# A change to a kernel

A Trainium2 kernel in raw Bass. Each change is traced through the code before it is run; then its result is given, and at the end why.

## The inputs

From the reference program:

~~~python
kernel_name = 'mk_rec_standalone_d1_rec_r8_21c91a'
~~~

The reference program's inputs, by name, type and shape:

~~~text
r_dense: float32 [512, 13]
r_sparse_idx: int32 [512, 26]
L0_rec_emb_tables: float32 [26, 12500, 64]
L0_rec_dw1: float32 [13, 64]
L0_rec_db1: float32 [64]
L0_rec_dw2: float32 [64, 64]
L0_rec_db2: float32 [64]
L0_rec_ow1: float32 [2079, 512]
L0_rec_ob1: float32 [512]
L0_rec_ow2: float32 [512, 256]
L0_rec_ob2: float32 [256]
L0_rec_ow3: float32 [256, 128]
L0_rec_ob3: float32 [128]
L0_rec_ow4: float32 [128, 1]
L0_rec_ob4: float32 [1]
~~~

## The kernel

This version passes the check below.

~~~python
from contextlib import ExitStack
import concourse.bass as bass
from concourse import mybir
B = 512
NF = 26
V = 12500
D = 64
ND = 13
NE = NF + 1
H1, H2, H3 = 512, 256, 128
P = 128
TILES = B // P
FIELD_CHUNKS = NF // 2
QUAD = 32
QUAD_COLS = [(1, 7), (7, 13), (13, 20), (20, 27)]
SLOTS = 7
ONES_ROW = NE
CHUNKS = FIELD_CHUNKS + SLOTS
W_GROUP = 4
W_GROUPS = CHUNKS // W_GROUP
W_RING = 3
FREE_AT = {0: 4, 8: 8, 16: 12, 24: 13}
HALF = P // 2
GRPS = HALF // 4
DENSE_X, DENSE_W1, DENSE_W2, DENSE_B1, DENSE_B2 = 0, B, B + D, B + 2 * D, B + 2 * D + 1
DENSE_COLS = B + 2 * D + 2
IDENT, OW2, OW3 = 0, P, P + 4 * H2
OW4 = OW3 + 2 * H3
OB2, OB3, OB4 = OW4 + 1, OW4 + 3, OW4 + 4
SMALL_COLS = OW4 + 5
F32 = mybir.dt.float32
F32R = mybir.dt.float32r
I32 = mybir.dt.int32
ACT = mybir.ActivationFunctionType
ALU = mybir.AluOpType
def build(nc, idx, tables, dense_pack, small_pack, w1, out):
    with ExitStack() as ctx:
        def sb(name, shape, dt=F32):
            return ctx.enter_context(nc.sbuf_tensor(name, shape, dt))
        def ps(name, shape):
            return ctx.enter_context(nc.psum_tensor(name, shape, F32))
        def sem(name):
            return ctx.enter_context(nc.semaphore(name))
        idx_raw = sb("idx_raw", [P, TILES, NF], I32)
        idx_wrap = sb("idx_wrap", [P, TILES, NF], I32)
        idx_pos = sb("idx_pos", [P, TILES, NF], I32)
        idx_lim = sb("idx_lim", [P, TILES, NF], I32)
        table_base = sb("table_base", [P, TILES, NF], I32)
        rows = sb("rows", [P, TILES, NF], I32)
        tile_rows = sb("tile_rows", [P, 2, NF], I32)
        gathered = sb("gathered", [P, NF, D])
        dense_sb = sb("dense_sb", [D, DENSE_COLS])
        small = sb("small", [P, SMALL_COLS])
        dense_h = sb("dense_h", [D, B])
        dense_emb = sb("dense_emb", [D, B])
        w_raw = sb("w_raw", [P, W_RING, W_GROUP, H1])
        w_hi = sb("w_hi", [P, CHUNKS, H1], F32R)
        w_lo = sb("w_lo", [P, CHUNKS, H1], F32R)
        emb = sb("emb", [P, NE, P])
        x_hi = sb("x_hi", [P, FIELD_CHUNKS, P], F32R)
        x_lo = sb("x_lo", [P, FIELD_CHUNKS, P], F32R)
        pairs = sb("pairs", [P, SLOTS, P])
        p_hi = sb("p_hi", [P, SLOTS, P], F32R)
        p_lo = sb("p_lo", [P, SLOTS, P], F32R)
        z1 = sb("z1", [P, H1])
        z1t = sb("z1t", [P, H1 // P, P])
        z2t = sb("z2t", [P, H2 // P, P])
        z3t = sb("z3t", [P, P])
        y = sb("y", [1, B])
        ident = small[:, IDENT:IDENT + P]
        ow2 = small[:, OW2:OW2 + 4 * H2].rearrange("p (k n) -> p k n", k=4)
        ow3 = small[:, OW3:OW3 + 2 * H3].rearrange("p (k n) -> p k n", k=2)
        ow4 = small[:, OW4:OW4 + 1]
        turned = [ps(f"turned{i}", [P, 4 * P]) for i in range(2)]
        acc = ps("acc", [P, H1])
        inter = [ps(f"inter{i}", [P, 512]) for i in range(2)]
        bank_a, bank_b, bank_c = (ps(f"bank_{x}", [P, 512]) for x in "abc")
        dense_mm1, dense_mm2 = bank_a[0:D, :], bank_b[0:D, :]
        z1_turned = [bank_a[:, 0:2 * P], bank_b[:, 0:2 * P]]
        z2_ps = [bank_c[:, 0:P], bank_a[:, 0:P]]
        z3_ps = bank_b[:, 0:P]
        y_ps = bank_c[0:1, 0:P]
        idx_in = sem("idx_in")
        base_made = sem("base_made")
        idx_step = sem("idx_step")
        rows_ready = sem("rows_ready")
        rows_copied = sem("rows_copied")
        dense_in = sem("dense_in")
        small_in = sem("small_in")
        w_in = [sem(f"w_in{i}") for i in range(W_RING)]
        w_hi_done = sem("w_hi_done")
        w_lo_done = sem("w_lo_done")
        dense_mm = sem("dense_mm")
        dense_act = sem("dense_act")
        ones_set = sem("ones_set")
        chunk_in = [sem(f"chunk_in{c}") for c in range(FIELD_CHUNKS)]
        chunk_free = sem("chunk_free")
        hi_done = sem("hi_done")
        raw_done = sem("raw_done")
        pool_went_on = sem("pool_went_on")
        pe_went_on = sem("pe_went_on")
        lo_done = sem("lo_done")
        dense_placed = sem("dense_placed")
        inter_done = sem("inter_done")
        moved_act = sem("moved_act")
        moved_dve = sem("moved_dve")
        p_hi_done = sem("p_hi_done")
        p_lo_done = sem("p_lo_done")
        acc_done = sem("acc_done")
        z1_done = sem("z1_done")
        z1_turn = sem("z1_turn")
        z1t_done = sem("z1t_done")
        z2_mm = sem("z2_mm")
        z2_act = sem("z2_act")
        z2_dve = sem("z2_dve")
        z3_mm = sem("z3_mm")
        z3_act = sem("z3_act")
        y_mm = sem("y_mm")
        y_done = sem("y_done")
        y_out = sem("y_out")
        block = ctx.enter_context(nc.Block())
        def moved(k, j, q):
            lo, hi = QUAD_COLS[q]
            src = inter[k][QUAD * j:QUAD * j + NE, 0:GRPS * NF].rearrange("p (n g) -> p n g", g=NF)
            dst = pairs[QUAD * q:QUAD * q + NE, 0:hi - lo, HALF * k:HALF * (k + 1)]
            return src[:, :, lo - 1:hi - 1], dst.rearrange("p s (n j) -> p n s j", j=4)[:, :, :, j]
        SPLIT_SLOTS = [(0, 4), (4, SLOTS)]
        @block.sync
        def _(sp):
            sp.dma_start(idx_raw[:], idx).then_inc(idx_in, 16)
            for g in range(W_GROUPS):
                if g >= W_RING:
                    sp.wait_ge(w_lo_done, g - W_RING + 1)
                sp.dma_start(w_raw[:, g % W_RING], w1[:, g * W_GROUP:(g + 1) * W_GROUP, :]) \
                  .then_inc(w_in[g % W_RING], 16)
            sp.wait_ge(y_done, TILES)
            sp.dma_start(out, y[:]).then_inc(y_out, 16)
            sp.wait_ge(y_out, 16)
        @block.gpsimd
        def _(pool):
            nc.gpsimd.iota(table_base[:], pattern=[[0, TILES], [V, NF]], base=0,
                           channel_multiplier=0).then_inc(base_made, 1)
            pool.wait_ge(rows_ready, 1)
            with pool.Fori(0, TILES // 2) as pair:
                for half in range(2):
                    t = pair * 2 + half
                    nc.gpsimd.tensor_copy(tile_rows[:, half, :], rows[:, bass.ds(t, 1), :]) \
                      .then_inc(rows_copied, 1)
                    pool.wait_ge(rows_copied, t + 1)
                    for s in range(NF):
                        c = s // 2
                        if s in FREE_AT:
                            pool.wait_ge(chunk_free, t * FIELD_CHUNKS + FREE_AT[s])
                            pool.sem_inc(pool_went_on, 1)
                        pool.indirect_dma_start(
                            out=gathered[:, s, :], out_offset=None, in_=tables,
                            in_offset=bass.IndirectOffsetOnAxis(ap=tile_rows[:, half, s:s + 1], axis=0),
                        ).then_inc(chunk_in[c], 16)
        @block.tensor
        def _(pe):
            pe.sem_inc(chunk_free, FIELD_CHUNKS)
            pe.wait_ge(dense_in, 16)
            nc.tensor.matmul(dense_mm1, dense_sb[0:ND, DENSE_W1:DENSE_W1 + D],
                             dense_sb[0:ND, DENSE_X:DENSE_X + B], start=True, stop=True).then_inc(dense_mm, 1)
            pe.wait_ge(dense_act, 1)
            nc.tensor.matmul(dense_mm2, dense_sb[:, DENSE_W2:DENSE_W2 + D],
                             dense_h[:], start=True, stop=True).then_inc(dense_mm, 1)
            pe.wait_ge(small_in, 16)
            def product(hi, lo, chunk, first=False, last=False):
                nc.tensor.matmul(acc[:], hi, w_hi[:, chunk, :], start=first, stop=False)
                nc.tensor.matmul(acc[:], hi, w_lo[:, chunk, :], start=False, stop=False)
                return nc.tensor.matmul(acc[:], lo, w_hi[:, chunk, :], start=False, stop=last)
            with pe.Fori(0, TILES) as t:
                def field_product(c):
                    if c % W_GROUP == 0:
                        pe.wait_ge(w_lo_done, c // W_GROUP + 1)
                    pe.wait_ge(lo_done, t * FIELD_CHUNKS + c + 1)
                    product(x_hi[:, c, :], x_lo[:, c, :], c, first=(c == 0))
                for c in range(FIELD_CHUNKS):
                    bank = turned[c % 2]
                    pe.wait_ge(chunk_in[c], t * 32 + 32)
                    if c >= 2:
                        pe.wait_ge(raw_done, t * NF + 2 * (c - 1))
                    nc.tensor.transpose(bank[:, 0:P], gathered[:, 2 * c:2 * c + 2, :]
                                        .rearrange("p f d -> p (f d)"), ident)
                    nc.tensor.transpose(bank[0:D, P:2 * P], gathered[:, 2 * c + 1, :], ident) \
                      .then_inc(chunk_free, 1)
                    if c:
                        field_product(c - 1)
                field_product(FIELD_CHUNKS - 1)
                pe.wait_ge(raw_done, (t + 1) * NF)
                pe.wait_ge(dense_placed, t + 1)
                pe.sem_inc(pe_went_on, 1)
                for b in range(P):
                    k, j, n = b // HALF, b % 4, b % HALF // 4
                    mm = nc.tensor.matmul(inter[k][QUAD * j:QUAD * j + NE, n * NF:(n + 1) * NF],
                                          emb[0:D, :, b], emb[0:D, 1:NE, b], start=True, stop=True)
                    if b % HALF == HALF - 1:
                        mm.then_inc(inter_done, 1)
                for n, (lo, hi) in enumerate(SPLIT_SLOTS):
                    pe.wait_ge(p_lo_done, t * 2 + n + 1)
                    if n == 0:
                        pe.wait_ge(w_lo_done, W_GROUPS)
                    for s in range(lo, hi):
                        mm = product(p_hi[:, s, :], p_lo[:, s, :], FIELD_CHUNKS + s, last=(s == SLOTS - 1))
                mm.then_inc(acc_done, 1)
                for k in range(H1 // P):
                    if k % 2 == 0:
                        pe.wait_ge(z1_done, t * 2 + k // 2 + 1)
                    mm = nc.tensor.transpose(z1_turned[k // 2][:, k % 2 * P:(k % 2 + 1) * P],
                                             z1[:, k * P:(k + 1) * P], ident)
                    if k % 2:
                        mm.then_inc(z1_turn, 1)
                for m in range(H2 // P):
                    for k in range(H1 // P):
                        if m == 0 and k % 2 == 0:
                            pe.wait_ge(z1t_done, t * 2 + k // 2 + 1)
                        mm = nc.tensor.matmul(z2_ps[m], ow2[:, k, m * P:(m + 1) * P],
                                              z1t[:, k, :], start=(k == 0), stop=(k == H1 // P - 1))
                    mm.then_inc(z2_mm, 1)
                pe.wait_ge(z2_act, t + 1)
                nc.tensor.matmul(z3_ps, ow3[:, 0, :], z2t[:, 0, :], start=True, stop=False)
                pe.wait_ge(z2_dve, t + 1)
                nc.tensor.matmul(z3_ps, ow3[:, 1, :], z2t[:, 1, :], start=False, stop=True) \
                  .then_inc(z3_mm, 1)
                pe.wait_ge(z3_act, t + 1)
                nc.tensor.matmul(y_ps, ow4, z3t[:], start=True, stop=True).then_inc(y_mm, 1)
        @block.scalar
        def _(act):
            act.dma_start(dense_sb[:], dense_pack).then_inc(dense_in, 16)
            act.dma_start(small[:], small_pack).then_inc(small_in, 16)
            act.wait_ge(dense_mm, 1)
            nc.scalar.activation(dense_h[:], dense_mm1, ACT.Relu,
                                 bias=dense_sb[:, DENSE_B1:DENSE_B1 + 1]).then_inc(dense_act, 1)
            act.wait_ge(dense_mm, 2)
            nc.scalar.activation(dense_emb[:], dense_mm2, ACT.Relu,
                                 bias=dense_sb[:, DENSE_B2:DENSE_B2 + 1]).then_inc(dense_act, 1)
            for g in range(W_GROUPS):
                act.wait_ge(w_in[g % W_RING], 16 * (g // W_RING + 1))
                nc.scalar.activation(w_hi[:, g * W_GROUP:(g + 1) * W_GROUP, :], w_raw[:, g % W_RING],
                                     ACT.Copy).then_inc(w_hi_done, 1)
            act.wait_ge(small_in, 16)
            with act.Fori(0, TILES) as t:
                for c in range(FIELD_CHUNKS):
                    bank = turned[c % 2]
                    act.wait_ge(chunk_free, t * FIELD_CHUNKS + FIELD_CHUNKS + c + 1)
                    nc.scalar.activation(emb[:, 1 + 2 * c, :], bank[:, 0:P], ACT.Copy).then_inc(raw_done, 1)
                    nc.scalar.activation(emb[0:D, 2 + 2 * c, :], bank[0:D, P:2 * P], ACT.Copy).then_inc(raw_done, 1)
                for k in range(2):
                    act.wait_ge(inter_done, t * 2 + k + 1)
                    for j in range(2):
                        for q in range(4):
                            src, dst = moved(k, j, q)
                            last = nc.scalar.activation(dst, src, ACT.Copy)
                    last.then_inc(moved_act, 1)
                act.wait_ge(moved_act, t * 2 + 2)
                act.wait_ge(moved_dve, t * 2 + 2)
                for lo, hi in SPLIT_SLOTS:
                    nc.scalar.activation(p_hi[:, lo:hi, :], pairs[:, lo:hi, :], ACT.Copy).then_inc(p_hi_done, 1)
                act.wait_ge(acc_done, t + 1)
                for k in range(2):
                    half = slice(k * H1 // 2, (k + 1) * H1 // 2)
                    nc.scalar.activation(z1[:, half], acc[:, half], ACT.Relu).then_inc(z1_done, 1)
                act.wait_ge(z2_mm, t * 2 + 1)
                nc.scalar.activation(z2t[:, 0, :], z2_ps[0], ACT.Relu,
                                     bias=small[:, OB2:OB2 + 1]).then_inc(z2_act, 1)
                act.wait_ge(z3_mm, t + 1)
                nc.scalar.activation(z3t[:], z3_ps, ACT.Relu,
                                     bias=small[:, OB3:OB3 + 1]).then_inc(z3_act, 1)
        @block.vector
        def _(dve):
            dve.wait_ge(idx_in, 16)
            nc.vector.tensor_scalar(idx_wrap[:], idx_raw[:], 0, V, ALU.is_lt, ALU.mult).then_inc(idx_step, 1)
            dve.wait_ge(idx_step, 1)
            nc.vector.tensor_tensor(idx_pos[:], idx_raw[:], idx_wrap[:], ALU.add).then_inc(idx_step, 1)
            dve.wait_ge(idx_step, 2)
            nc.vector.tensor_scalar(idx_lim[:], idx_pos[:], 0, V - 1, ALU.max, ALU.min).then_inc(idx_step, 1)
            dve.wait_ge(idx_step, 3)
            dve.wait_ge(base_made, 1)
            nc.vector.tensor_tensor(rows[:], idx_lim[:], table_base[:], ALU.add).then_inc(rows_ready, 1)
            nc.vector.memset(pairs[:], 1.0).then_inc(ones_set, 1)
            for g in range(W_GROUPS):
                dve.wait_ge(w_hi_done, g + 1)
                part = slice(g * W_GROUP, (g + 1) * W_GROUP)
                nc.vector.tensor_tensor(w_lo[:, part, :], w_raw[:, g % W_RING], w_hi[:, part, :],
                                        ALU.subtract).then_inc(w_lo_done, 1)
            dve.wait_ge(dense_act, 2)
            dve.wait_ge(ones_set, 1)
            dve.wait_ge(small_in, 16)
            with dve.Fori(0, TILES) as t:
                tile = bass.ds(t * P, P)
                nc.vector.tensor_copy(emb[0:D, 0, :], dense_emb[:, tile])
                nc.vector.tensor_copy(pairs[0:D, SLOTS - 1, :], dense_emb[:, tile]).then_inc(dense_placed, 1)
                for c in range(FIELD_CHUNKS):
                    dve.wait_ge(raw_done, t * NF + 2 * c + 1)
                    nc.vector.tensor_copy(x_hi[:, c, :], emb[:, 1 + 2 * c, :]).then_inc(hi_done, 1)
                    dve.wait_ge(hi_done, t * FIELD_CHUNKS + c + 1)
                    nc.vector.tensor_tensor(x_lo[:, c, :], emb[:, 1 + 2 * c, :], x_hi[:, c, :],
                                            ALU.subtract).then_inc(lo_done, 1)
                for k in range(2):
                    dve.wait_ge(inter_done, t * 2 + k + 1)
                    for j in range(2, 4):
                        for q in range(4):
                            src, dst = moved(k, j, q)
                            last = nc.vector.tensor_copy(dst, src)
                    last.then_inc(moved_dve, 1)
                for n, (lo, hi) in enumerate(SPLIT_SLOTS):
                    dve.wait_ge(p_hi_done, t * 2 + n + 1)
                    nc.vector.tensor_tensor(p_lo[:, lo:hi, :], pairs[:, lo:hi, :], p_hi[:, lo:hi, :],
                                            ALU.subtract).then_inc(p_lo_done, 1)
                for k in range(2):
                    dve.wait_ge(z1_turn, t * 2 + k + 1)
                    nc.vector.tensor_copy(z1t[:, 2 * k:2 * k + 2, :],
                                          z1_turned[k].rearrange("p (k b) -> p k b", k=2)).then_inc(z1t_done, 1)
                dve.wait_ge(z2_mm, t * 2 + 2)
                nc.vector.tensor_scalar(z2t[:, 1, :], z2_ps[1], small[:, OB2 + 1:OB2 + 2], 0.0,
                                        ALU.add, ALU.max).then_inc(z2_dve, 1)
                dve.wait_ge(y_mm, t + 1)
                nc.vector.tensor_scalar(y[:, tile], y_ps, small[0:1, OB4:OB4 + 1], None,
                                        ALU.add).then_inc(y_done, 1)
def lay_out(inputs):
    import numpy as np
    def given(name):
        return np.asarray(inputs[name])
    ow1 = given("L0_rec_ow1")
    w1 = np.zeros((P, CHUNKS, H1), ow1.dtype)
    fields = ow1[D:NE * D].reshape(FIELD_CHUNKS, P, H1)
    w1[:, 0:FIELD_CHUNKS] = fields.transpose(1, 0, 2)
    for q, (lo, hi) in enumerate(QUAD_COLS):
        for g in range(lo, hi):
            for f in range(g):
                pair = NE * D + f * NE - f * (f + 1) // 2 + g - f - 1
                w1[QUAD * q + f, FIELD_CHUNKS + g - lo] = ow1[pair]
    w1[0:D, CHUNKS - 1] = ow1[0:D]
    w1[ONES_ROW, FIELD_CHUNKS] = given("L0_rec_ob1")
    dense_pack = np.zeros((D, DENSE_COLS), ow1.dtype)
    dense_pack[0:ND, DENSE_X:DENSE_X + B] = given("r_dense").T
    dense_pack[0:ND, DENSE_W1:DENSE_W1 + D] = given("L0_rec_dw1")
    dense_pack[:, DENSE_W2:DENSE_W2 + D] = given("L0_rec_dw2")
    dense_pack[:, DENSE_B1] = given("L0_rec_db1")
    dense_pack[:, DENSE_B2] = given("L0_rec_db2")
    small = np.zeros((P, SMALL_COLS), ow1.dtype)
    small[:, IDENT:IDENT + P] = np.eye(P, dtype=ow1.dtype)
    small[:, OW2:OW2 + 4 * H2] = given("L0_rec_ow2").reshape(4, P, H2).transpose(1, 0, 2).reshape(P, -1)
    small[:, OW3:OW3 + 2 * H3] = given("L0_rec_ow3").reshape(2, P, H3).transpose(1, 0, 2).reshape(P, -1)
    small[:, OW4:OW4 + 1] = given("L0_rec_ow4")
    small[:, OB2:OB2 + 2] = given("L0_rec_ob2").reshape(2, P).T
    small[:, OB3] = given("L0_rec_ob3")
    small[0, OB4] = given("L0_rec_ob4")[0]
    idx = given("r_sparse_idx").reshape(TILES, P, NF).transpose(1, 0, 2)
    return {
        "idx": np.ascontiguousarray(idx),
        "tables": given("L0_rec_emb_tables").reshape(NF * V, D),
        "dense_pack": dense_pack,
        "small_pack": small,
        "w1": w1,
    }
def kernel(**inputs):
    import concourse.bacc as bacc
    from concourse.bass_utils import run_bass_kernel_spmd
    nc = bacc.Bacc("TRN2", target_bir_lowering=False, num_devices=1)
    arrays = lay_out(inputs)
    args = [nc.dram_tensor(name, a.shape, mybir.dt.from_np(a.dtype), kind="ExternalInput").ap()
            for name, a in arrays.items()]
    out = nc.dram_tensor("out", (1, B), F32, kind="ExternalOutput").ap()
    build(nc, *args, out)
    got = run_bass_kernel_spmd(nc, [arrays], core_ids=[0])
    return got.results[0]["out"].reshape(B, 1)
~~~

## The check

Each version is built for the chip and then run in the instruction-level simulator with its race detector on. The run must end, and the outputs must be finite and agree with the reference within bounds. A version can fail by a data race, a semaphore race, a deadlock, NaN or inf, wrong values, a read of memory that it has not written, or a refusal by the build. The simulator fills memory that was never written with NaN and refuses most reads of bytes that still belong to an earlier tile. The race detector takes semaphore waits and drains, with what follows from them, as order. Queue order serves between TensorE's matmuls and transposes, except in the row-tile case below; on another engine it does not order a compute instruction's write after an earlier compute instruction's read, whatever the distance. It also counts as data races, when nothing orders them, two engines on one PSUM bank and 32-partition quadrant, reads included; two matmuls from different row tiles of one tiling mode into one bank and quadrant; and two Pool instructions in which different Q7 cores both read or both write the same 16 partitions, the cores being counted from each operand's start partition. A wait on an engine's compute instruction covers its earlier compute instructions. Most reads of SBUF or PSUM bytes last written under another tensor's name are refused, padding included.

## Change 1, to the kernel above

~~~diff
--- before.py
+++ after.py
@@ -12,9 +12,16 @@
 TILES = B // P
 FIELD_CHUNKS = NF // 2
 QUAD = 32
-QUAD_COLS = [(1, 7), (7, 13), (13, 20), (20, 27)]
 SLOTS = 7
-ONES_ROW = NE
+EARLY_CHUNKS = 8
+EARLY = 2 * EARLY_CHUNKS // 4
+QUAD_SLOTS = [6, 6, 7, 7]
+PLACES = 4 * SLOTS
+DENSE_PLACE = SLOTS - 1
+IDLE_PLACE = 2 * SLOTS - 1
+SPARSE_PLACES = ([SLOTS * q + s for q in range(4) for s in range(EARLY)]
+                 + [SLOTS * q + s for q in range(4) for s in range(EARLY, QUAD_SLOTS[q])])
+ONES_ROW = PLACES
 CHUNKS = FIELD_CHUNKS + SLOTS
 W_GROUP = 4
 W_GROUPS = CHUNKS // W_GROUP
@@ -22,6 +29,8 @@
 FREE_AT = {0: 4, 8: 8, 16: 12, 24: 13}
 HALF = P // 2
 GRPS = HALF // 4
+AHEAD = 5
+FIRST, LAST = 0, TILES - 1
 DENSE_X, DENSE_W1, DENSE_W2, DENSE_B1, DENSE_B2 = 0, B, B + D, B + 2 * D, B + 2 * D + 1
 DENSE_COLS = B + 2 * D + 2
 IDENT, OW2, OW3 = 0, P, P + 4 * H2
@@ -56,7 +65,7 @@
         w_raw = sb("w_raw", [P, W_RING, W_GROUP, H1])
         w_hi = sb("w_hi", [P, CHUNKS, H1], F32R)
         w_lo = sb("w_lo", [P, CHUNKS, H1], F32R)
-        emb = sb("emb", [P, NE, P])
+        emb = sb("emb", [P, PLACES, P])
         x_hi = sb("x_hi", [P, FIELD_CHUNKS, P], F32R)
         x_lo = sb("x_lo", [P, FIELD_CHUNKS, P], F32R)
         pairs = sb("pairs", [P, SLOTS, P])
@@ -74,12 +83,12 @@
         turned = [ps(f"turned{i}", [P, 4 * P]) for i in range(2)]
         acc = ps("acc", [P, H1])
         inter = [ps(f"inter{i}", [P, 512]) for i in range(2)]
-        bank_a, bank_b, bank_c = (ps(f"bank_{x}", [P, 512]) for x in "abc")
+        bank_a, bank_b = (ps(f"bank_{x}", [P, 512]) for x in "ab")
         dense_mm1, dense_mm2 = bank_a[0:D, :], bank_b[0:D, :]
         z1_turned = [bank_a[:, 0:2 * P], bank_b[:, 0:2 * P]]
-        z2_ps = [bank_c[:, 0:P], bank_a[:, 0:P]]
-        z3_ps = bank_b[:, 0:P]
-        y_ps = bank_c[0:1, 0:P]
+        z2_ps = [bank_a[:, 0:P], bank_b[:, 0:P]]
+        z3_ps = bank_a[:, 0:P]
+        y_ps = bank_b[0:1, 0:P]
         idx_in = sem("idx_in")
         base_made = sem("base_made")
         idx_step = sem("idx_step")
@@ -119,12 +128,19 @@
         y_done = sem("y_done")
         y_out = sem("y_out")
         block = ctx.enter_context(nc.Block())
-        def moved(k, j, q):
-            lo, hi = QUAD_COLS[q]
-            src = inter[k][QUAD * j:QUAD * j + NE, 0:GRPS * NF].rearrange("p (n g) -> p n g", g=NF)
-            dst = pairs[QUAD * q:QUAD * q + NE, 0:hi - lo, HALF * k:HALF * (k + 1)]
-            return src[:, :, lo - 1:hi - 1], dst.rearrange("p s (n j) -> p n s j", j=4)[:, :, :, j]
-        SPLIT_SLOTS = [(0, 4), (4, SLOTS)]
+        SPLIT_SLOTS = [(0, EARLY), (EARLY, SLOTS)]
+        def place(s):
+            return SPARSE_PLACES[s]
+        def move(copy, k, quads, lo, hi):
+            for j in quads:
+                for q in range(4):
+                    top = min(hi, QUAD_SLOTS[q])
+                    src = inter[k][QUAD * j:QUAD * j + PLACES, 0:GRPS * PLACES] \
+                        .rearrange("p (n g) -> p n g", g=PLACES)[:, :, SLOTS * q + lo:SLOTS * q + top]
+                    dst = pairs[QUAD * q:QUAD * q + PLACES, lo:top, HALF * k:HALF * (k + 1)] \
+                        .rearrange("p s (n j) -> p n s j", j=4)[:, :, :, j]
+                    last = copy(dst, src)
+            return last
         @block.sync
         def _(sp):
             sp.dma_start(idx_raw[:], idx).then_inc(idx_in, 16)
@@ -170,40 +186,42 @@
                 nc.tensor.matmul(acc[:], hi, w_hi[:, chunk, :], start=first, stop=False)
                 nc.tensor.matmul(acc[:], hi, w_lo[:, chunk, :], start=False, stop=False)
                 return nc.tensor.matmul(acc[:], lo, w_hi[:, chunk, :], start=False, stop=last)
-            with pe.Fori(0, TILES) as t:
-                def field_product(c):
-                    if c % W_GROUP == 0:
-                        pe.wait_ge(w_lo_done, c // W_GROUP + 1)
-                    pe.wait_ge(lo_done, t * FIELD_CHUNKS + c + 1)
-                    product(x_hi[:, c, :], x_lo[:, c, :], c, first=(c == 0))
-                for c in range(FIELD_CHUNKS):
-                    bank = turned[c % 2]
-                    pe.wait_ge(chunk_in[c], t * 32 + 32)
-                    if c >= 2:
-                        pe.wait_ge(raw_done, t * NF + 2 * (c - 1))
-                    nc.tensor.transpose(bank[:, 0:P], gathered[:, 2 * c:2 * c + 2, :]
-                                        .rearrange("p f d -> p (f d)"), ident)
-                    nc.tensor.transpose(bank[0:D, P:2 * P], gathered[:, 2 * c + 1, :], ident) \
-                      .then_inc(chunk_free, 1)
-                    if c:
-                        field_product(c - 1)
-                field_product(FIELD_CHUNKS - 1)
-                pe.wait_ge(raw_done, (t + 1) * NF)
+            def turn(t, c):
+                bank = turned[c % 2]
+                pe.wait_ge(chunk_in[c], t * 32 + 32)
+                if c >= 2:
+                    pe.wait_ge(raw_done, t * NF + 2 * (c - 1))
+                nc.tensor.transpose(bank[:, 0:P], gathered[:, 2 * c:2 * c + 2, :]
+                                    .rearrange("p f d -> p (f d)"), ident)
+                nc.tensor.transpose(bank[0:D, P:2 * P], gathered[:, 2 * c + 1, :], ident) \
+                  .then_inc(chunk_free, 1)
+            def field_product(t, c):
+                if c % W_GROUP == 0:
+                    pe.wait_ge(w_lo_done, c // W_GROUP + 1)
+                pe.wait_ge(lo_done, t * FIELD_CHUNKS + c + 1)
+                product(x_hi[:, c, :], x_lo[:, c, :], c, first=(c == 0))
+            def interactions(t, chunks, lo, hi):
+                pe.wait_ge(raw_done, t * NF + 2 * chunks)
                 pe.wait_ge(dense_placed, t + 1)
                 pe.sem_inc(pe_went_on, 1)
                 for b in range(P):
                     k, j, n = b // HALF, b % 4, b % HALF // 4
-                    mm = nc.tensor.matmul(inter[k][QUAD * j:QUAD * j + NE, n * NF:(n + 1) * NF],
-                                          emb[0:D, :, b], emb[0:D, 1:NE, b], start=True, stop=True)
+                    to = inter[k][QUAD * j:QUAD * j + PLACES, n * PLACES:(n + 1) * PLACES]
+                    of = emb[0:D, :, b]
+                    if hi - lo < SLOTS:
+                        to = to.rearrange("p (q s) -> p q s", q=4)[:, :, lo:hi]
+                        of = of.rearrange("p (q s) -> p q s", q=4)[:, :, lo:hi]
+                    mm = nc.tensor.matmul(to, emb[0:D, :, b], of, start=True, stop=True)
                     if b % HALF == HALF - 1:
                         mm.then_inc(inter_done, 1)
-                for n, (lo, hi) in enumerate(SPLIT_SLOTS):
-                    pe.wait_ge(p_lo_done, t * 2 + n + 1)
-                    if n == 0:
-                        pe.wait_ge(w_lo_done, W_GROUPS)
-                    for s in range(lo, hi):
-                        mm = product(p_hi[:, s, :], p_lo[:, s, :], FIELD_CHUNKS + s, last=(s == SLOTS - 1))
-                mm.then_inc(acc_done, 1)
+            def pair_product(t, part):
+                pe.wait_ge(p_lo_done, t * 2 + part + 1)
+                pe.wait_ge(w_lo_done, W_GROUPS)
+                for s in range(*SPLIT_SLOTS[part]):
+                    mm = product(p_hi[:, s, :], p_lo[:, s, :], FIELD_CHUNKS + s, last=(s == SLOTS - 1))
+                if part:
+                    mm.then_inc(acc_done, 1)
+            def z1_to_features(t):
                 for k in range(H1 // P):
                     if k % 2 == 0:
                         pe.wait_ge(z1_done, t * 2 + k // 2 + 1)
@@ -211,6 +229,7 @@
                                              z1[:, k * P:(k + 1) * P], ident)
                     if k % 2:
                         mm.then_inc(z1_turn, 1)
+            def layer2(t):
                 for m in range(H2 // P):
                     for k in range(H1 // P):
                         if m == 0 and k % 2 == 0:
@@ -218,13 +237,62 @@
                         mm = nc.tensor.matmul(z2_ps[m], ow2[:, k, m * P:(m + 1) * P],
                                               z1t[:, k, :], start=(k == 0), stop=(k == H1 // P - 1))
                     mm.then_inc(z2_mm, 1)
+            def layer3(t):
                 pe.wait_ge(z2_act, t + 1)
                 nc.tensor.matmul(z3_ps, ow3[:, 0, :], z2t[:, 0, :], start=True, stop=False)
                 pe.wait_ge(z2_dve, t + 1)
                 nc.tensor.matmul(z3_ps, ow3[:, 1, :], z2t[:, 1, :], start=False, stop=True) \
                   .then_inc(z3_mm, 1)
+            def layer4(t):
                 pe.wait_ge(z3_act, t + 1)
                 nc.tensor.matmul(y_ps, ow4, z3t[:], start=True, stop=True).then_inc(y_mm, 1)
+            for c in range(AHEAD):
+                turn(0, c)
+                if c:
+                    field_product(0, c - 1)
+            field_product(0, AHEAD - 1)
+            with pe.Fori(0, LAST) as t:
+                for c in range(AHEAD, FIELD_CHUNKS):
+                    turn(t, c)
+                    if c > AHEAD:
+                        field_product(t, c - 1)
+                field_product(t, FIELD_CHUNKS - 1)
+                interactions(t, FIELD_CHUNKS, 0, SLOTS)
+                turn(t + 1, 0)
+                turn(t + 1, 1)
+                pair_product(t, 0)
+                turn(t + 1, 2)
+                pair_product(t, 1)
+                turn(t + 1, 3)
+                z1_to_features(t)
+                field_product(t + 1, 0)
+                turn(t + 1, 4)
+                field_product(t + 1, 1)
+                layer2(t)
+                field_product(t + 1, 2)
+                layer3(t)
+                field_product(t + 1, 3)
+                layer4(t)
+                field_product(t + 1, 4)
+            for c in range(AHEAD, EARLY_CHUNKS):
+                turn(LAST, c)
+                if c > AHEAD:
+                    field_product(LAST, c - 1)
+            field_product(LAST, EARLY_CHUNKS - 1)
+            interactions(LAST, EARLY_CHUNKS, 0, EARLY)
+            for c in range(EARLY_CHUNKS, FIELD_CHUNKS):
+                turn(LAST, c)
+                if c > EARLY_CHUNKS:
+                    field_product(LAST, c - 1)
+                if c == EARLY_CHUNKS + 1:
+                    pair_product(LAST, 0)
+            interactions(LAST, FIELD_CHUNKS, EARLY, SLOTS)
+            field_product(LAST, FIELD_CHUNKS - 1)
+            pair_product(LAST, 1)
+            z1_to_features(LAST)
+            layer2(LAST)
+            layer3(LAST)
+            layer4(LAST)
         @block.scalar
         def _(act):
             act.dma_start(dense_sb[:], dense_pack).then_inc(dense_in, 16)
@@ -240,33 +308,58 @@
                 nc.scalar.activation(w_hi[:, g * W_GROUP:(g + 1) * W_GROUP, :], w_raw[:, g % W_RING],
                                      ACT.Copy).then_inc(w_hi_done, 1)
             act.wait_ge(small_in, 16)
-            with act.Fori(0, TILES) as t:
-                for c in range(FIELD_CHUNKS):
-                    bank = turned[c % 2]
-                    act.wait_ge(chunk_free, t * FIELD_CHUNKS + FIELD_CHUNKS + c + 1)
-                    nc.scalar.activation(emb[:, 1 + 2 * c, :], bank[:, 0:P], ACT.Copy).then_inc(raw_done, 1)
-                    nc.scalar.activation(emb[0:D, 2 + 2 * c, :], bank[0:D, P:2 * P], ACT.Copy).then_inc(raw_done, 1)
+            def raw(t, c):
+                bank = turned[c % 2]
+                act.wait_ge(chunk_free, t * FIELD_CHUNKS + FIELD_CHUNKS + c + 1)
+                nc.scalar.activation(emb[:, place(2 * c), :], bank[:, 0:P], ACT.Copy).then_inc(raw_done, 1)
+                nc.scalar.activation(emb[0:D, place(2 * c + 1), :], bank[0:D, P:2 * P], ACT.Copy) \
+                  .then_inc(raw_done, 1)
+            def moves(n, lo, hi):
                 for k in range(2):
-                    act.wait_ge(inter_done, t * 2 + k + 1)
-                    for j in range(2):
-                        for q in range(4):
-                            src, dst = moved(k, j, q)
-                            last = nc.scalar.activation(dst, src, ACT.Copy)
-                    last.then_inc(moved_act, 1)
-                act.wait_ge(moved_act, t * 2 + 2)
-                act.wait_ge(moved_dve, t * 2 + 2)
-                for lo, hi in SPLIT_SLOTS:
-                    nc.scalar.activation(p_hi[:, lo:hi, :], pairs[:, lo:hi, :], ACT.Copy).then_inc(p_hi_done, 1)
+                    act.wait_ge(inter_done, n + k + 1)
+                    move(lambda dst, src: nc.scalar.activation(dst, src, ACT.Copy), k, (0, 1), lo, hi) \
+                        .then_inc(moved_act, 1)
+                act.wait_ge(moved_act, n + 2)
+                act.wait_ge(moved_dve, n + 2)
+            def pairs_hi(part):
+                part = slice(*SPLIT_SLOTS[part])
+                nc.scalar.activation(p_hi[:, part, :], pairs[:, part, :], ACT.Copy).then_inc(p_hi_done, 1)
+            def z1_relu(t):
                 act.wait_ge(acc_done, t + 1)
                 for k in range(2):
                     half = slice(k * H1 // 2, (k + 1) * H1 // 2)
                     nc.scalar.activation(z1[:, half], acc[:, half], ACT.Relu).then_inc(z1_done, 1)
+            def z2_z3_relu(t):
                 act.wait_ge(z2_mm, t * 2 + 1)
                 nc.scalar.activation(z2t[:, 0, :], z2_ps[0], ACT.Relu,
                                      bias=small[:, OB2:OB2 + 1]).then_inc(z2_act, 1)
                 act.wait_ge(z3_mm, t + 1)
                 nc.scalar.activation(z3t[:], z3_ps, ACT.Relu,
                                      bias=small[:, OB3:OB3 + 1]).then_inc(z3_act, 1)
+            for c in range(AHEAD):
+                raw(0, c)
+            with act.Fori(0, LAST) as t:
+                for c in range(AHEAD, FIELD_CHUNKS):
+                    raw(t, c)
+                moves(t * 2, 0, SLOTS)
+                pairs_hi(0)
+                pairs_hi(1)
+                for c in range(3):
+                    raw(t + 1, c)
+                z1_relu(t)
+                for c in range(3, AHEAD):
+                    raw(t + 1, c)
+                z2_z3_relu(t)
+            for c in range(AHEAD, EARLY_CHUNKS):
+                raw(LAST, c)
+            moves(LAST * 2, 0, EARLY)
+            pairs_hi(0)
+            for c in range(EARLY_CHUNKS, FIELD_CHUNKS):
+                raw(LAST, c)
+            moves(LAST * 2 + 2, EARLY, SLOTS)
+            pairs_hi(1)
+            z1_relu(LAST)
+            z2_z3_relu(LAST)
         @block.vector
         def _(dve):
             dve.wait_ge(idx_in, 16)
@@ -279,45 +372,74 @@
             dve.wait_ge(base_made, 1)
             nc.vector.tensor_tensor(rows[:], idx_lim[:], table_base[:], ALU.add).then_inc(rows_ready, 1)
             nc.vector.memset(pairs[:], 1.0).then_inc(ones_set, 1)
+            nc.vector.memset(emb[:, IDLE_PLACE, :], 0.0).then_inc(ones_set, 1)
             for g in range(W_GROUPS):
                 dve.wait_ge(w_hi_done, g + 1)
                 part = slice(g * W_GROUP, (g + 1) * W_GROUP)
                 nc.vector.tensor_tensor(w_lo[:, part, :], w_raw[:, g % W_RING], w_hi[:, part, :],
                                         ALU.subtract).then_inc(w_lo_done, 1)
             dve.wait_ge(dense_act, 2)
-            dve.wait_ge(ones_set, 1)
+            dve.wait_ge(ones_set, 2)
             dve.wait_ge(small_in, 16)
-            with dve.Fori(0, TILES) as t:
+            def dense_place(t):
                 tile = bass.ds(t * P, P)
-                nc.vector.tensor_copy(emb[0:D, 0, :], dense_emb[:, tile])
+                if t is not FIRST:
+                    dve.wait_ge(p_lo_done, t * 2)
+                nc.vector.tensor_copy(emb[0:D, DENSE_PLACE, :], dense_emb[:, tile])
                 nc.vector.tensor_copy(pairs[0:D, SLOTS - 1, :], dense_emb[:, tile]).then_inc(dense_placed, 1)
-                for c in range(FIELD_CHUNKS):
-                    dve.wait_ge(raw_done, t * NF + 2 * c + 1)
-                    nc.vector.tensor_copy(x_hi[:, c, :], emb[:, 1 + 2 * c, :]).then_inc(hi_done, 1)
-                    dve.wait_ge(hi_done, t * FIELD_CHUNKS + c + 1)
-                    nc.vector.tensor_tensor(x_lo[:, c, :], emb[:, 1 + 2 * c, :], x_hi[:, c, :],
-                                            ALU.subtract).then_inc(lo_done, 1)
+            def split(t, c):
+                x = emb[:, place(2 * c), :]
+                dve.wait_ge(raw_done, t * NF + 2 * c + 1)
+                nc.vector.tensor_copy(x_hi[:, c, :], x).then_inc(hi_done, 1)
+                dve.wait_ge(hi_done, t * FIELD_CHUNKS + c + 1)
+                nc.vector.tensor_tensor(x_lo[:, c, :], x, x_hi[:, c, :], ALU.subtract).then_inc(lo_done, 1)
+            def moves(n, lo, hi):
                 for k in range(2):
-                    dve.wait_ge(inter_done, t * 2 + k + 1)
-                    for j in range(2, 4):
-                        for q in range(4):
-                            src, dst = moved(k, j, q)
-                            last = nc.vector.tensor_copy(dst, src)
-                    last.then_inc(moved_dve, 1)
-                for n, (lo, hi) in enumerate(SPLIT_SLOTS):
-                    dve.wait_ge(p_hi_done, t * 2 + n + 1)
-                    nc.vector.tensor_tensor(p_lo[:, lo:hi, :], pairs[:, lo:hi, :], p_hi[:, lo:hi, :],
-                                            ALU.subtract).then_inc(p_lo_done, 1)
+                    dve.wait_ge(inter_done, n + k + 1)
+                    move(nc.vector.tensor_copy, k, (2, 3), lo, hi).then_inc(moved_dve, 1)
+            def pairs_lo(t, part):
+                dve.wait_ge(p_hi_done, t * 2 + part + 1)
+                part = slice(*SPLIT_SLOTS[part])
+                nc.vector.tensor_tensor(p_lo[:, part, :], pairs[:, part, :], p_hi[:, part, :],
+                                        ALU.subtract).then_inc(p_lo_done, 1)
+            def z1_features(t):
                 for k in range(2):
                     dve.wait_ge(z1_turn, t * 2 + k + 1)
                     nc.vector.tensor_copy(z1t[:, 2 * k:2 * k + 2, :],
                                           z1_turned[k].rearrange("p (k b) -> p k b", k=2)).then_inc(z1t_done, 1)
+            def z2_and_y(t):
                 dve.wait_ge(z2_mm, t * 2 + 2)
                 nc.vector.tensor_scalar(z2t[:, 1, :], z2_ps[1], small[:, OB2 + 1:OB2 + 2], 0.0,
                                         ALU.add, ALU.max).then_inc(z2_dve, 1)
                 dve.wait_ge(y_mm, t + 1)
-                nc.vector.tensor_scalar(y[:, tile], y_ps, small[0:1, OB4:OB4 + 1], None,
+                nc.vector.tensor_scalar(y[:, bass.ds(t * P, P)], y_ps, small[0:1, OB4:OB4 + 1], None,
                                         ALU.add).then_inc(y_done, 1)
+            dense_place(FIRST)
+            for c in range(AHEAD):
+                split(0, c)
+            with dve.Fori(0, LAST) as t:
+                for c in range(AHEAD, FIELD_CHUNKS):
+                    split(t, c)
+                moves(t * 2, 0, SLOTS)
+                pairs_lo(t, 0)
+                pairs_lo(t, 1)
+                dense_place(t + 1)
+                for c in range(3):
+                    split(t + 1, c)
+                z1_features(t)
+                for c in range(3, AHEAD):
+                    split(t + 1, c)
+                z2_and_y(t)
+            for c in range(AHEAD, EARLY_CHUNKS):
+                split(LAST, c)
+            moves(LAST * 2, 0, EARLY)
+            pairs_lo(LAST, 0)
+            for c in range(EARLY_CHUNKS, FIELD_CHUNKS):
+                split(LAST, c)
+            moves(LAST * 2 + 2, EARLY, SLOTS)
+            pairs_lo(LAST, 1)
+            z1_features(LAST)
+            z2_and_y(LAST)
 def lay_out(inputs):
     import numpy as np
     def given(name):
@@ -326,11 +448,12 @@
     w1 = np.zeros((P, CHUNKS, H1), ow1.dtype)
     fields = ow1[D:NE * D].reshape(FIELD_CHUNKS, P, H1)
     w1[:, 0:FIELD_CHUNKS] = fields.transpose(1, 0, 2)
-    for q, (lo, hi) in enumerate(QUAD_COLS):
-        for g in range(lo, hi):
-            for f in range(g):
-                pair = NE * D + f * NE - f * (f + 1) // 2 + g - f - 1
-                w1[QUAD * q + f, FIELD_CHUNKS + g - lo] = ow1[pair]
+    places = [DENSE_PLACE, *SPARSE_PLACES]
+    for g in range(1, NE):
+        q, slot = divmod(places[g], SLOTS)
+        for f in range(g):
+            pair = NE * D + f * NE - f * (f + 1) // 2 + g - f - 1
+            w1[QUAD * q + places[f], FIELD_CHUNKS + slot] = ow1[pair]
     w1[0:D, CHUNKS - 1] = ow1[0:D]
     w1[ONES_ROW, FIELD_CHUNKS] = given("L0_rec_ob1")
     dense_pack = np.zeros((D, DENSE_COLS), ow1.dtype)
~~~

### Trace

1. The hunks, in order.
- Constants: `EARLY_CHUNKS = 8`, `EARLY = 4`, `PLACES = 28`, `DENSE_PLACE = 6`, `IDLE_PLACE = 13`, `ONES_ROW = 28`. `SPARSE_PLACES` = 0-3, 7-10, 14-17, 21-24, then 4, 5, 11, 12, 18, 19, 20, 25, 26, 27.
- `AHEAD = 5`, `FIRST = 0`, `LAST = 3`.
- `emb` grows to [128, 28, 128].
- `bank_c` goes; `z2_ps` = [`bank_a`, `bank_b`], `z3_ps` in `bank_a`, `y_ps` in `bank_b`.
- `move` replaces `moved`; it reads `inter[k]` on 28 partitions and 448 columns.
- PE: helpers, a prologue, a loop over t = 0..2 interleaving tile t+1, an epilogue with two `interactions` calls.
- ACT and DVE: the same three parts; DVE gains a memset of `emb[:, IDLE_PLACE, :]` and a `p_lo_done` wait.
- `lay_out`: `w1` rows follow the places.

2. First reads of `emb`. In the loop `interactions` waits `raw_done >= 26t+26` and reads `emb[0:D, :, b]`, all 28 places. Places 6 and 13 come from DVE and are covered by `dense_placed >= t+1`, which follows the memset on DVE. The epilogue's first call waits `raw_done >= 78+16 = 94`; the ten late places hold tile 2's values, written under the name `emb`. Those stale rows meet `w1` rows `places[f]` with f < g only; for an early g these are place 6 or early places, so stale rows meet zero weights. Nothing unwritten is read.

3. `turned` across tiles. `turn(t+1, 0)` has no `raw_done` wait, but `interactions(t, 13, ...)` just before it waited for 26t+26, covering chunk 12 in bank 0 and chunk 11 in bank 1. `turn(t+1, 2)` waits `26(t+1)+2`, the two copies of chunk 0. Closed by those waits.

4. `acc` reuse. `field_product(t+1, 0)` has `start=True` on `acc`. Does it overtake ACT's reads? It follows `z1_to_features(t)`, whose k = 2 waits `z1_done >= 2t+2`, the second Relu. Closed.

5. The shared banks. `layer2` m = 0 writes `bank_a` after `z1t_done >= 2t+1`; m = 1 writes `bank_b` after the wait for 2t+2 taken at m = 0, k = 2. `layer3` writes `bank_a` after `z2_act >= t+1`. `layer4` writes `bank_b` after `z2_dve >= t+1`. `z1_to_features(t+1)` writes `bank_b` again: is DVE's read of `y_ps` done? PE first waits `lo_done` for chunk 5 of tile t+1, and that `split` follows `z2_and_y(t)` on DVE; a wait on an engine's compute instruction covers its earlier compute instructions. `bank_a` was released by `z3_act >= t+1`.

6. Loop progress, t = 0. ACT: moves, `pairs_hi` twice, `raw(1, 0..2)`, then `z1_relu(0)` waiting `acc_done >= 1`. PE: `turn(1, 2)` needs `raw_done >= 28`, given by `raw(1, 0)`; `turn(1, 3)` needs 30, given by `raw(1, 1)`; `turn(1, 4)` needs 32, given by `raw(1, 2)`. All precede `z1_relu`. `field_product(1, 3)` needs `lo_done >= 17`: `split(1, 3)` follows `z1_features(0)` and needs `raw_done >= 33` from `raw(1, 3)`, which sits before `z2_z3_relu`. Pool's wait at s = 0 of tile 1 is `chunk_free >= 17`, met after `turn(0, 3)` with the initial 13; s = 8 needs 21, after `turn(0, 7)`. No cycle, and trips 1 and 2 repeat this with shifted counts.

7. Loop writes into `emb`. `raw(t+1, 0)` waits `chunk_free`, raised by `turn(t+1, 0)`, which follows the interaction matmuls on TensorE; ACT also waited `inter_done >= 2t+2`. DVE's reads of tile t precede `moved_dve >= 2t+2`, which ACT waited for. `dense_place(t+1)` follows DVE's `inter_done >= 2t+2` wait, and `p_lo_done >= 2(t+1)` orders the `pairs` write after `pairs_lo(t, 1)`, itself after `p_hi_done`. `t is not FIRST` skips this wait only for the prologue. Ordered.

8. Epilogue, first interaction. It raises `inter_done` to 7 and 8. `inter` was last read by the moves of tile 2; PE waited `p_lo_done >= 5` and 6, which follow `p_hi_done`, which follows `moved_act` and `moved_dve >= 6`. ACT then runs `raw(3, 8..12)` after `inter_done >= 8`, so the late places are rewritten only after the matmuls read them.

9. Epilogue, second interaction. It writes `inter[k]` columns of slots 4-6, same banks. Are the early moves finished? `pair_product(LAST, 0)` at c = 9 waits `p_lo_done >= 7`, behind `p_hi_done >= 7`, behind `moved_act >= 8` and `moved_dve >= 8`. The `raw_done >= 104` wait says the same through ACT. During the matmuls DVE runs `split(3, 12)`, only reading `emb`. `moves(8, ...)` waits 9 and 10; ACT reads quadrants 0-1 and DVE 2-3. The second moves write slots 4.. of `pairs`, disjoint from slots 0-3 read by `pairs_lo(3, 0)`; tile 2's reads of slots 4-6 are covered through `inter_done >= 9`, later on PE than `p_lo_done >= 6`.

10. Epilogue progress. `turn(3, 8)` needs `raw_done >= 92`, met. `turn(3, 9)` needs 94, met; `field_product(3, 8)` is issued at c = 9 and needs `lo_done >= 48`, from `split(3, 8)` after `pairs_lo(3, 0)` and `raw(3, 8)`; these depend only on `inter_done >= 8` and `turn(3, 8)`. `field_product(3, 12)` needs `lo_done >= 52`, given before DVE's second moves. `last=` still falls on s = 6, the final `acc` matmul.

11. PSUM written-bits. Every interaction matmul has `start=True, stop=True` and overwrites. The Trainium skill, page "PSUM — Partial Sum Buffer", states that such a matmul clears bits over the bank and quadrant, not data, so earlier columns stay readable. All use 64 rows from partition 0, one row tile. The output spans 28 partitions from 0, 32, 64 or 96, and 16·28 = 448 ≤ 512 columns. The new `to` is [28, 4, 4] or [28, 4, 3] with later steps 7 and 1 inside the row; `of` steps 7·128 and 128 elements. The Trainium skill, page "SBUF — State Buffer", requires partitions from dim 0 only and steps under 32768; both hold. The odd-run warning concerns 1- and 2-byte transposes, and these are fp32 matmuls.

12. Values. Slot 6 of quadrants 0-1 is skipped by `top = min(hi, QUAD_SLOTS[q])` and holds the dense embedding on partitions 0-63, matching `w1[0:D, CHUNKS - 1]`; quadrants 2-3 use rows 64 and up there. Moves write rows 32q..32q+27, so row 28, slot 0 keeps 1.0 for the bias. Field 2c sits at `place(2c)`, and `places[g]` = `SPARSE_PLACES[g-1]` agrees. Row 13 is zero against zero weights.

13. Space. SBUF grows by 512 bytes per partition; PSUM drops to seven banks.

14. Weighing. No race, cycle or wrong index was found. The riskiest new access is the second `interactions(LAST, ...)` write into banks just read by ACT and DVE, closed by `pe.wait_ge(p_lo_done, t * 2 + part + 1)`; next is the strided matmul output. The forecast is a pass.

Verdict before the run: it passes the check (chance of passing: 77 in 100).

### Result

The version passed the check.

## Why change 1 passed

A near version failed with a data race:

~~~text
RaceCondition: Single-core race (core 0)
WRITE(pairs) without proper synchronization with prior op READ(pairs) which is DVE instruction #57, but this WRITE is only synchronized with DVE instructions through #55.
Prior Instruction I-1444 : DVE TensorTensor wait:S[p_hi_done]>=R[DVE_tmp_1430] out=[dt.float32r@p_lo_set+512:[[896, 128], [1, 384]]] in=[dt.float32@pairs_set+512:[[896, 128], [1, 384]], dt.float32r@p_hi_set+512:[[896, 128], [1, 384]]] op=AluOpType.subtract  update:S[p_lo_done]++1
Current Instruction I-1454 : DVE TensorCopy out=[dt.float32@pairs_set+768:[[896, 64], [1, 128]]] in=[dt.float32@dense_emb_set:R[DVE_tmp_1452][[512, 64], [1, 128]]]  update:S[dense_placed]++1
~~~

From that version to this one:

~~~diff
--- before.py
+++ after.py
@@ -31,5 +31,5 @@
 GRPS = HALF // 4
 AHEAD = 5
-LAST = TILES - 1
+FIRST, LAST = 0, TILES - 1
 DENSE_X, DENSE_W1, DENSE_W2, DENSE_B1, DENSE_B2 = 0, B, B + D, B + 2 * D, B + 2 * D + 1
 DENSE_COLS = B + 2 * D + 2
@@ -384,4 +384,6 @@
             def dense_place(t):
                 tile = bass.ds(t * P, P)
+                if t is not FIRST:
+                    dve.wait_ge(p_lo_done, t * 2)
                 nc.vector.tensor_copy(emb[0:D, DENSE_PLACE, :], dense_emb[:, tile])
                 nc.vector.tensor_copy(pairs[0:D, SLOTS - 1, :], dense_emb[:, tile]).then_inc(dense_placed, 1)
@@ -413,5 +415,5 @@
                 nc.vector.tensor_scalar(y[:, bass.ds(t * P, P)], y_ps, small[0:1, OB4:OB4 + 1], None,
                                         ALU.add).then_inc(y_done, 1)
-            dense_place(0)
+            dense_place(FIRST)
             for c in range(AHEAD):
                 split(0, c)
~~~

The tightest place is `dense_place(t + 1)`, which the change moves directly behind `pairs_lo(t, 1)` on DVE. `pairs_lo(t, 1)` reads `pairs[:, 4:7, :]`; the copy into `pairs[0:D, SLOTS - 1, :]` overwrites slot 6 of that range.

The deciding rule comes from the check: outside TensorE, queue order does not order a compute instruction's write after an earlier compute instruction's read. `dve.wait_ge(p_lo_done, t * 2)` supplies the order. Called with t + 1 it waits for 2t + 2 (2, 4, 6), the increment of `pairs_lo(t, 1)` itself.

The near version lacks that wait, and its message names the pair. I-1444 reads `pairs_set+512` over 384 elements, slots 4-6, and updates `p_lo_done`. I-1454 writes `pairs_set+768` on 64 partitions, slot 6, and updates `dense_placed`. The write was synchronized through #55, likely the last move, while the read is #57.

In the kernel before the change the same copy opened the next trip, behind `dve.wait_ge(y_mm, t + 1)`, which TensorE raises after waiting on both `p_lo_done` counts.

The Trainium skill, page "VectorE: DVE Perf Modes", measures stale same-engine reads after writes. It does not say whether this write after a read harms a chip; that is not run.

The trace in hindsight. The forecast was right. Step 7 decided it: it tied `p_lo_done >= 2(t+1)` to the `pairs` write after `pairs_lo(t, 1)`, the pair that the near version's message names. Step 14 ranked the second `interactions(LAST, ...)` write as the riskiest access; the near run shows a fault at `dense_place`, and a version without the waits of step 9 is not run. The result settles the doubt of steps 11 and 14: the build accepts the strided [28, 4, 4] and [28, 4, 3] matmul outputs and the simulator's values agree. No step rested on left-out lines.

To carry over. When a pipelining change moves a next-tile write up behind this tile's last read of the same buffer on DVE, list the waits that used to stand between the two, and check that the write is still ordered after the read by a wait or an explicit drain, as here by a wait on the reader's own semaphore at the right count.
